# A change to a kernel

A Trainium2 kernel in raw Bass. Each change is traced through the code before it is run; then its result is given, and at the end why.

## The inputs

From the reference program:

~~~python
kernel_name = 'mk_vit_tower_cls_d1_tok_img1024_r4_459782'
~~~

The reference program's inputs, by name, type and shape:

~~~text
x: float32 [16, 96, 96, 3]
cls_tok: float32 [1, 1, 256]
L0_tok_W_proj: float32 [256, 768]
L0_tok_b_proj: float32 [256]
L0_tok_pos_emb: float32 [36, 256]
L0_attn_W_qkv: float32 [256, 768]
L0_attn_b_qkv: float32 [768]
L0_attn_W_out: float32 [256, 256]
L0_attn_b_out: float32 [256]
L0_ffn_w_red: float32 [256, 16]
L0_ffn_wg: float32 [8, 16]
L0_ffn_w1: float32 [8, 256, 1024]
L0_ffn_b1: float32 [8, 1024]
L0_ffn_w2: float32 [8, 1024, 256]
L0_ffn_b2: float32 [8, 256]
~~~

## The kernel

This version passes the check below. Parts that the changes do not touch are left out, as marked.

~~~python
from contextlib import ExitStack
import numpy as np
import concourse.bass as bass
from concourse import mybir
ALU = mybir.AluOpType
ACT = mybir.ActivationFunctionType
F32 = mybir.dt.float32
BF16 = mybir.dt.bfloat16
U32 = mybir.dt.uint32
I32 = mybir.dt.int32
AX = mybir.AxisListType
B, PATCHES, D, HEADS, DH = 16, 36, 256, 16, 16
S = PATCHES + 1
T = B * S
P = 128
NT = -(-T // P)
TP = NT * P
TAIL = T - (NT - 1) * P
PD = 768
KE = PD // P
KD = D // P
HH = HEADS // KD
HS = HH * S
PAIRS = B // 2
ROW_B = 64
ROWS = ROW_B + S
HQ = HEADS // 4
QS = HQ * S
ALLS = HEADS * S
GH = 3
CH = -(-HEADS // GH)
GS = GH * S
VW = DH + 1
VI = HEADS * VW
HALF = T // 2
HALF_T = -(-HALF // P)
E, F = 8, 1024
FT = F // P
OVF = (T + E * (P - 1)) // P - E
RING = 4
EPS = 1e-5
WARM = 6
NOROW = 1024
APART = 1024
BY_PE = 3
EARLY = 3
ROW = 2 * D + 128
ONCHIP = 2
_F = {}
# ... lines 50 to 55 left out
NF = _at
_B = {}
# ... lines 58 to 61 left out
NB = _at
PROJ_AT = {-(-min(P * (j + 1), T) // (2 * S)) - 1 + 3: j for j in range(NT)}
STEPS = max(PROJ_AT) + 1
LAST = PAIRS - 1
SPLIT = ((0, 32), (32, S))
VALUES_AT = (0, 1, 2, 2, 6)
DV = D + E
def constants():
    cf = np.zeros((P, NF), np.float32)
    p = np.arange(P)
    def put(name, v):
        a, b = _F[name]
        cf[:, a:b] = v
# ... lines 75 to 89 left out
    def putb(name, v):
        a, b = _B[name]
        cb[:, a:b] = v
# ... lines 93 to 95 left out
    putb("causal", np.tile(causal, (1, HH)))
    putb("ones", 1.0)
    putb("before", p[:, None] < p[None])
    putb("base", np.tile(APART // P * (1 + np.arange(E)), NT)[None])
    slot = np.arange(ONCHIP * P)
    iota = (APART * (1 + slot // P) + slot % P).astype(np.float32).reshape(1, ONCHIP * P)
    return cf, cb.astype(np.dtype("bfloat16")), iota
def vit_tower(nc, embed_in, places_in, b_proj, w_qkv, b_qk, b_v, w_out, w_out_t, b_out, b_out_c, wg, w_red_t, w1, b1, w2, b2,
              cf_d, cb_d, iota_d, out):
    ctx = ExitStack()
    with ctx:
        def sb(name, shape, dt=F32):
            return ctx.enter_context(nc.sbuf_tensor(name, shape, dt))
        def sem(name):
            return ctx.enter_context(nc.semaphore(name))
        slot_d = nc.dram_tensor("slot_scratch", [(E + 1) * APART, ROW], F32, kind="Internal").ap()
        of_expert = slot_d[APART:, :].rearrange("(e a) n -> a e n", a=APART)
        v_d = nc.dram_tensor("v_scratch", [TP, D], F32, kind="Internal").ap()
        cf = sb("cf", [P, NF])
        cb = sb("cb", [P, NB], BF16)
        def C(name):
            a, b = _F[name]
            return cf[:, a:b]
        def CB(name):
            a, b = _B[name]
            return cb[:, a:b]
        ident = C("ident")
        iota = sb("iota", [P, ONCHIP * P])
        pos = sb("pos", [P, NT, D])
        bproj = sb("bproj", [P, D])
# ... lines 126 to 131 left out
        bout = sb("bout", [P, D])
        b1s = sb("b1s", [P, E, FT])
        b1o = sb("b1o", [P, OVF, FT])
        b2s = sb("b2s", [P, E, D])
        b2o = sb("b2o", [P, OVF, D])
# ... lines 137 to 146 left out
        WG = wout[:, :, D:D + E]
# ... lines 148 to 156 left out
        kbd = wide[:, :].rearrange("p (c b h s) -> p c b h s", c=KD, b=B, h=HQ)
        place32 = wide[:, 0:NT * ONCHIP * P].rearrange("p (j s) -> p j s", j=NT)
        probs = sb("probs", [ROWS, 2, CH * GS])
        probst = sb("probst", [GS, 2, CH * ROWS])
# ... lines 161 to 205 left out
        def late(n):
            at[0] += n
            return early[:, at[0] - n:at[0]]
        rows = late(RING * ROW).rearrange("p (r n) -> p r n", r=RING)
        more = wide[:, NT * ONCHIP * P:NT * ONCHIP * P + (E - RING) * ROW].rearrange("p (r n) -> p r n", r=E - RING)
        gt = late(2 * FT * P).rearrange("p (b f n) -> p b f n", b=2, f=FT)
        xt = late(2 * KD * P).rearrange("p (b k n) -> p b k n", b=2, k=KD)
        yout = pos[:, 0:2, :]
        hsum = sb("hsum", [P, 2, D])
        def row_of(t):
            r = t % E
            return rows[:, r, :] if r < RING else more[:, r - RING, :]
        w1s = sb("w1s", [P, RING, KD, F])
        w2s = sb("w2s", [P, RING, FT, D])
        vrow = hz[:, :, 0:D]
        v3 = [w[0:GS, RING - 1, :, :].rearrange("p a b -> p (a b)").rearrange("p (b d) -> p b d", d=D)
              for w in (w1s, w2s)]
        ps = ctx.enter_context(nc.psum_tensor("ps", [P, 8, 512], F32))
        BP, BO, BZ = 4, 6, 7
        QK_BANK = ((3, 4, 0, 1), (7, 6, 7, 7))
        BC, BIN, BX = 3, 0, ((6, 5), (BZ, 4))
        PROJ_BANK = (BZ, BZ, BZ, 1, 2)
# ... lines 228 to 232 left out
        def o_bank(u):
            return BO if u < LAST - 1 else LAST - u
        names = """loaded_pos loaded_bproj loaded_iota pos_ready loaded_cf loaded_cb loaded_wqkv loaded_wout loaded_bqk
# ... lines 236 to 242 left out
            hot_ready keyu_ready esum_ready score_ready cum_ps place32_dve
            nil_ready slots_cleared ids_ready spread spill_cleared soon_ps soon0_ready soon1_ready count_ps count_ready hsum_ready
            xt_ps xt_ready hidden_ps gelu_ready y_ps y_ready
            meta_ready
# ... lines 247 to 254 left out
        def tile_of(t):
            b1t = b1s[:, t, :] if t < E else b1o[:, t - E, :]
            b2t = b2s[:, t, :] if t < E else b2o[:, t - E, :]
            return t % RING, b1t, b2t
        @block.sync
        def _(sp):
# ... lines 261 to 267 left out
            def load_expert(t):
                r = t % RING
                if t >= RING:
                    sp.wait_ge(q["y_ps"], t - RING + 1)
                sp.dma_start(w1s[:, r, :, :], w1[t].rearrange("(k p) f -> p k f", p=P)).then_inc(loaded_w[r], 16)
                sp.dma_start(w2s[:, r, :, :], w2[t].rearrange("(k p) d -> p k d", p=P)).then_inc(loaded_w[r], 16)
# ... lines 274 to 295 left out
            def load_rows(t):
                sp.dma_start(row_of(t), of_expert[0:P, t, :]).then_inc(gathered[t], 16)
            sp.wait_ge(q["spread"], 16 * NT)
            for t in (*range(ONCHIP, RING), *range(ONCHIP), *range(RING, E)):
                load_rows(t)
            for t in range(RING, E):
# ... lines 302 to 330 left out
        def _(act):
# ... lines 332 to 338 left out
            def save_turned(j):
                act.wait_ge(q["xnt_ps"], j + 1)
                nc.scalar.activation(xnt[:, :, j * P:(j + 1) * P],
                                     ps[:, 5 + 2 * (j % 2), 0:KD * P].rearrange("p (k n) -> p k n", k=KD),
                                     ACT.Copy).then_inc(q["xnt_ready"], 1)
            def save_values(j):
                act.wait_ge(q["vrow_ps"], j + 1)
                nc.scalar.activation(hz[:, j, 0:DV], ps[:, VALUES_AT[j], 0:DV], ACT.Copy).then_inc(q["vrow_ready"], 1)
            def second_rows(j):
                act.wait_ge(q["veps2_ready"], j + 1)
                nc.scalar.activation(hz[:, j, 0:D], ps[:, PROJ_BANK[j], 0:D], ACT.Copy)
                act.wait_ge(q["shift2_ready"], j - BY_PE + 1)
                nc.scalar.activation(hz[:, j, D:2 * D], ps[:, PROJ_BANK[j], 0:D], ACT.Identity,
                                     bias=shift2[:, j:j + 1], scale=rstd2[:, j:j + 1]).then_inc(q["z_act"], 1)
            def second_keys(a):
                act.wait_ge(q["qk_ps"], 4 * a + 2)
                for hd in range(HQ):
                    m = nc.scalar.activation(kbd[:, 1, a * B // 2:(a + 1) * B // 2, hd, :],
                                             ps[:, QK_BANK[a][1], 0:HALF].rearrange("p (b s) -> p b s", s=S),
                                             ACT.Identity, bias=bkm[:, hd:hd + 1], scale=C("kmask")[:, hd:hd + 1])
                m.then_inc(q["k1_ready"], 1)
            def second_queries(a):
                act.wait_ge(q["qk_ps"], 4 * a + 4)
                nc.scalar.activation(qt[:, 1, a * HALF:(a + 1) * HALF], ps[:, QK_BANK[a][3], 0:HALF],
                                     ACT.Identity, bias=bqs[:, 1:2], scale=DH ** -0.5).then_inc(q["q1_ready"], 1)
            def exponentials(u):
                act.wait_ge(q["shifted_ready"], u + 1)
                nc.scalar.activation(probs[:, u % 2, 0:ALLS], probs[:, u % 2, 0:ALLS], ACT.Exp).then_inc(q["probs_ready"], 1)
# ... lines 367 to 383 left out
            def save_output(u):
                act.wait_ge(q["ot_ps"], u + 1)
                for c in range(KD):
                    src = ps[:, o_bank(u), VI + c * ROWS:VI + c * ROWS + 2 * ROW_B].rearrange("p (a s) -> p a s", a=2)[:, :, 0:S]
                    nc.scalar.activation(ot[:, c, u * 2 * S:(u + 1) * 2 * S].rearrange("p (a s) -> p a s", a=2),
                                         src, ACT.Identity, bias=bv[:, c:c + 1]).then_inc(q["ot_ready"], 1)
            def save_probs(u):
                if u >= 2:
                    act.wait_ge(q["o_ps"], u - 1)
                for half in range(2):
                    act.wait_ge(q["probst_ps"], 2 * u + half + 1)
                    nc.scalar.activation(probst[:, u % 2, half * GH * ROWS:(half + 1) * GH * ROWS],
                                         ps[0:GS, BP + half, 0:GH * ROWS], ACT.Copy).then_inc(q["probst_ready"], 1)
            def weigh(j):
                act.wait_ge(q["rstd2_ready"], j + 1)
                nc.scalar.activation(elow[:, j, :], low[:, j, :], ACT.Exp, scale=rstd2[:, j:j + 1],
                                     accum_out=esum[:, j:j + 1]).then_inc(q["esum_ready"], 1)
# ... lines 401 to 414 left out
            for j in range(BY_PE, NT):
                second_rows(j)
            for t in range(ONCHIP):
                act.wait_ge(q["soon_ps"], KD * t + 1)
                nc.scalar.activation(xt[:, t, 0, :], ps[:, BX[t][0], 0:P], ACT.Copy).then_inc(q["soon0_ready"], 1)
# ... lines 420 to 424 left out
            def gelu(t):
                b1t = tile_of(t)[1]
                if t >= 2:
                    act.wait_ge(q["y_ps"], t - 1)
                for f in range(FT):
                    if f % 4 == 0:
                        act.wait_ge(q["hidden_ps"], 2 * t + f // 4 + 1)
                    nc.scalar.activation(gt[:, t % 2, f, :],
                                         ps[:, 2 * (t % 2) + f // 4, (f % 4) * P:(f % 4 + 1) * P],
                                         ACT.Gelu, bias=b1t[:, f:f + 1]).then_inc(q["gelu_ready"], 1)
# ... lines 435 to 443 left out
        def _(pe):
            def embed(k, j):
                return nc.tensor.matmul(ps[:, j, 0:D], emb[:, k, j * P:(j + 1) * P], emb[:, k, TP:TP + D],
                                        start=(k == 0), stop=(k == KE - 1))
# ... lines 448 to 482 left out
            def turn_normalised(j):
                pe.wait_ge(q["xn_ready"], j + 1)
                if j >= 2:
                    pe.wait_ge(q["xnt_ready"], j - 1)
                for k in range(KD):
                    m = nc.tensor.transpose(ps[:, 5 + 2 * (j % 2), k * P:(k + 1) * P], xn[:, j, k * P:(k + 1) * P], ident)
                m.then_inc(q["xnt_ps"], 1)
            def value_rows(j):
                pe.wait_ge(q["xnt_ready"], j + 1)
                if j < HALF_T:
                    pe.wait_ge(q["h_saved"], j + 1)
                elif j == HALF_T:
                    pe.wait_ge(q["vrow_ready"], HALF_T)
                else:
                    pe.wait_ge(q["wg_ready"], 1)
                for k in range(KD):
                    m = nc.tensor.matmul(ps[:, VALUES_AT[j], 0:DV], xnt[:, k, j * P:(j + 1) * P],
                                         wqkv[:, k, 2 * D:3 * D + E], start=(k == 0), stop=(k == KD - 1))
                m.then_inc(q["vrow_ps"], 1)
            def keys_or_queries(a, n):
                col = (D, D + P, 0, P)[n]
                for k in range(KD):
                    m = nc.tensor.matmul(ps[:, QK_BANK[a][n], 0:HALF], wqkv[:, k, col:col + P],
                                         xnt[:, k, a * HALF:(a + 1) * HALF], start=(k == 0), stop=(k == KD - 1))
                m.then_inc(q["qk_ps"], 1)
            def scores(u):
                bank = 2 * (u % 2)
                if u == 0:
                    for n in ("k0_ready", "k1_ready", "q0_ready", "q1_ready"):
                        pe.wait_ge(q[n], 1)
                if u == PAIRS // 2:
                    for n in ("k0_ready", "k1_ready", "q0_ready", "q1_ready"):
                        pe.wait_ge(q[n], 2)
                if u >= 2:
                    pe.wait_ge(q["shifted_ready"], u - 1)
                for r, a in ((0, 0), (1, 1), (0, 1), (1, 0)):
                    w = (ROW_B, S)[a]
                    rows_r = slice(r * ROW_B, (r + 1) * ROW_B)
                    nc.tensor.matmul(ps[a * ROW_B:a * ROW_B + w, bank + r, 0:2 * QS], CB("seat")[rows_r, 0:w],
                                     CB("causal")[rows_r, :], start=True, stop=False,
                                     tile_position=(r * ROW_B, a * ROW_B))
                for c in range(KD):
                    for r, a in ((0, 0), (1, 1), (0, 1), (1, 0)):
                        w = (ROW_B, S)[a]
                        t0 = (2 * u + a) * S
                        rows_r = slice(r * ROW_B, (r + 1) * ROW_B)
                        m = nc.tensor.matmul(ps[a * ROW_B:a * ROW_B + w, bank + r, c * QS:(c + 1) * QS],
                                             qt[rows_r, c, t0:t0 + w],
                                             kbd[rows_r, c, 2 * u + a, :, :].rearrange("p h s -> p (h s)"),
                                             start=False, stop=(c == KD - 1), tile_position=(r * ROW_B, a * ROW_B))
                m.then_inc(q["scores_ps"], 1)
            pe.wait_ge(q["loaded_wqkv"], 16)
            turn_normalised(0)
            turn_normalised(1)
            value_rows(0)
            turn_normalised(2)
            value_rows(1)
            value_rows(2)
            pe.wait_ge(q["h_saved"], NT)
            keys_or_queries(0, 0)
            keys_or_queries(0, 1)
            pe.wait_ge(q["vrow_ready"], HALF_T - 1)
            for j in range(HALF_T, NT):
                turn_normalised(j)
            keys_or_queries(0, 2)
            keys_or_queries(0, 3)
            for j in range(HALF_T, NT):
                value_rows(j)
            pe.wait_ge(q["loaded_cb"], 16)
            pe.wait_ge(q["pads_ready"], 1)
            scores(0)
            keys_or_queries(1, 0)
            pe.wait_ge(q["vrow_ready"], NT)
            keys_or_queries(1, 1)
            def transposed(u):
                pe.wait_ge(q["probs_ready"], u + 1)
                for half in range(2):
                    if u >= 1:
                        pe.wait_ge(q["probst_ready"], 2 * (u - 1) + half + 1)
                    for g in range(GH):
                        at = (half * GH + g) * GS
                        m = nc.tensor.transpose(ps[0:GS, BP + half, g * ROWS:(g + 1) * ROWS],
                                                probs[:, u % 2, at:at + GS], ident[0:ROWS, 0:ROWS])
                    m.then_inc(q["probst_ps"], 1)
            def attend(u):
                pe.wait_ge(q["v_ready"], u + 1)
                if u == 0:
                    pe.wait_ge(q["k1_ready"], 2)
                elif u < LAST - 1:
                    pe.wait_ge(q["ot_ready"], KD * u)
                for g in range(CH):
                    if g % GH == 0:
                        pe.wait_ge(q["probst_ready"], 2 * u + g // GH + 1)
                    n = min(GH, HEADS - g * GH) * VW
                    for a, w in ((0, ROW_B), (1, S)):
                        col = (2 * u + a) * VI + g * GH * VW
                        at = g * ROWS + a * ROW_B
                        m = nc.tensor.matmul(ps[a * ROW_B:a * ROW_B + w, o_bank(u), g * GH * VW:g * GH * VW + n],
                                             probst[:, u % 2, at:at + w], vbd[:, col:col + n], start=True, stop=True)
                m.then_inc(q["o_ps"], 1)
            def turned(u):
                pe.wait_ge(q["o_ready"], u + 1)
                for c in range(KD):
                    m = nc.tensor.transpose(ps[:, o_bank(u), VI + c * ROWS:VI + (c + 1) * ROWS],
                                            o[:, u % 2, c * P:(c + 1) * P], ident[0:ROWS, 0:ROWS])
                m.then_inc(q["ot_ps"], 1)
            def project(j):
                for k in range(KD):
                    m = nc.tensor.matmul(ps[:, PROJ_BANK[j], 0:DV], ot[:, k, j * P:(j + 1) * P], wout[:, k, :],
                                         start=(k == 0 and j < BY_PE), stop=(k == KD - 1))
                m.then_inc(q["proj_ps"], 1)
            def own_row(j):
                pe.wait_ge(q["hb_ready"], j + 1)
                pe.wait_ge(q["hg_ready"], j + 1)
                nc.tensor.matmul(ps[:, PROJ_BANK[j], 0:DV], ident, h[:, j, :], start=True, stop=False)
            def count_before(j0, j1):
                part = cum[:, j0 * E:j1 * E]
                nc.tensor.matmul(part, CB("ones"), CB("base")[:, j0 * E:j1 * E], start=True, stop=False)
                pe.wait_ge(q["hot_ready"], 1 if j0 == 0 else 2)
                for i in range(j1 - 1):
                    a = max(i + 1, j0)
                    nc.tensor.matmul(cum[:, a * E:j1 * E], CB("ones"),
                                     hotb[:, i, :].unsqueeze(1).to_broadcast([P, j1 - a, E]), start=False, stop=False)
                nc.tensor.matmul(part, CB("before"), hotb[:, j0:j1, :].rearrange("p j e -> p (j e)"),
                                 start=False, stop=True).then_inc(q["cum_ps"], 1)
            def dispatch(j):
                if j < BY_PE:
                    pe.wait_ge(q["z_pool"], j + 1)
                else:
                    pe.wait_ge(q["z_act"], j - BY_PE + 1)
                pe.wait_ge(q["place32_dve"], j + 1)
                for t in range(ONCHIP):
                    for k in range(KD):
                        m = nc.tensor.matmul(ps[:, BX[t][k], 0:P], hz[:, j, D + k * P:D + (k + 1) * P],
                                             place32[:, j, t * P:(t + 1) * P], start=(j == 0), stop=(j == NT - 1))
                        if j == NT - 1:
                            m.then_inc(q["soon_ps"], 1)
            for i in range(1, PAIRS):
                scores(i)
                if i >= 3:
                    turned(i - 3)
                transposed(i - 1)
                if i == 1:
                    pe.wait_ge(q["k0_ready"], 2)
                    keys_or_queries(1, 2)
                if i >= 2:
                    attend(i - 2)
                if i == 2:
                    pe.wait_ge(q["q0_ready"], 2)
                    keys_or_queries(1, 3)
                if i in PROJ_AT:
                    j = PROJ_AT[i]
                    if j == 0:
                        pe.wait_ge(q["loaded_wout"], 16)
                        pe.wait_ge(q["q1_ready"], 2)
                    else:
                        pe.wait_ge(q["h2_ready"], j)
                    pe.wait_ge(q["ot_ready"], KD * (i - 2))
                    project(j)
            attend(PAIRS - 2)
            turned(PAIRS - 3)
            transposed(LAST)
            turned(PAIRS - 2)
            pe.wait_ge(q["h2_ready"], 2)
            pe.wait_ge(q["lg_ready"], 2)
            pe.wait_ge(q["ot_ready"], KD * (PAIRS - 2))
            project(2)
            attend(LAST)
            pe.wait_ge(q["ot_ready"], KD * (PAIRS - 1))
            own_row(3)
            project(3)
            turned(LAST)
            own_row(4)
            count_before(0, EARLY)
            pe.wait_ge(q["ot_ready"], KD * PAIRS)
            project(4)
            pe.wait_ge(q["h2_ready"], BY_PE)
            for j in range(EARLY - 1):
                dispatch(j)
            count_before(EARLY, NT)
            dispatch(EARLY - 1)
            for j in range(NT):
                m = nc.tensor.matmul(cntp, CB("ones"), hotb[:, j, :], start=(j == 0), stop=(j == NT - 1))
            m.then_inc(q["count_ps"], 1)
            for j in range(EARLY, NT):
                dispatch(j)
            def turn_rows(t):
                pe.wait_ge(gathered[t % E], 16 * (t // E + 1))
                if t >= ONCHIP + 2:
                    pe.wait_ge(q["xt_ready"], t - ONCHIP - 1)
                for k in range(KD):
                    m = nc.tensor.transpose(ps[:, 6 + t % 2, k * P:(k + 1) * P],
                                            row_of(t)[:, D + k * P:D + (k + 1) * P], ident)
                m.then_inc(q["xt_ps"], 1)
            def hidden(t):
                r = t % RING
                pe.wait_ge(loaded_w[r], 32 * (t // RING + 1) + (32 if t >= E else 0))
                if t == 0:
                    pe.wait_ge(q["count_ready"], 1)
                if t < ONCHIP:
                    pe.wait_ge(q["soon0_ready"], t + 1)
                    pe.wait_ge(q["soon1_ready"], t + 1)
                else:
                    pe.wait_ge(q["xt_ready"], t - ONCHIP + 1)
                    pe.wait_ge(q["gelu_ready"], FT * (t - 1))
                for f in range(FT):
                    for k in range(KD):
                        m = nc.tensor.matmul(ps[:, 2 * (t % 2) + f // 4, (f % 4) * P:(f % 4 + 1) * P],
                                             w1s[:, r, k, f * P:(f + 1) * P], xt[:, t % 2, k, :],
                                             start=(k == 0), stop=(k == KD - 1))
                    if f % 4 == 3:
                        m.then_inc(q["hidden_ps"], 1)
            def down(t):
                r = t % RING
                if t >= 2:
                    pe.wait_ge(q["y_ready"], t - 1)
                for f in range(FT):
                    if t == 1 and f == FT // 2:
                        turn_rows(2)
                    pe.wait_ge(q["gelu_ready"], FT * t + f + 1)
                    m = nc.tensor.matmul(ps[:, 4 + t % 2, 0:D], gt[:, t % 2, f, :], w2s[:, r, f, :],
                                         start=(f == 0), stop=(f == FT - 1))
                m.then_inc(q["y_ps"], 1)
            hidden(0)
            hidden(1)
            down(0)
            down(1)
            turn_rows(3)
            hidden(2)
            for t in range(3, E):
                hidden(t)
                if t + 1 < E:
                    turn_rows(t + 1)
                down(t - 1)
            down(E - 1)
            pe.wait_ge(q["meta_ready"], 1)
            n = pe.value_load(meta[0:1, 2 * OVF:2 * OVF + 1], min_val=0, max_val=OVF)
            for i in range(OVF):
                with pe.If(n > i):
                    turn_rows(E + i)
                    hidden(E + i)
                    down(E + i)
        @block.vector
        def _(dve):
            chain = [0]
            def link(ins):
                chain[0] += 1
                ins.then_inc(q["dve_chain"], 1)
                dve.wait_ge(q["dve_chain"], chain[0])
            V = nc.vector
            V.memset(nil[:, 0:2 * D], 0.0).then_inc(q["blank_ready"], 1)
            dve.wait_ge(q["loaded_cf"], 16)
            dve.wait_ge(q["loaded_wg"], 16)
            link(V.tensor_tensor(wgsq[:, :], wgs[:, :], wgs[:, :], ALU.mult))
            V.tensor_reduce(wgv[:, 0:1], wgsq[:, :], AX.X, ALU.add).then_inc(q["wg_sq"], 1)
            dve.wait_ge(q["wg_norm"], 1)
            link(V.tensor_scalar(wgv[:, 2:3], wgv[:, 1:2], 1e-4, None, ALU.max))
            link(V.reciprocal(wgv[:, 3:4], wgv[:, 2:3]))
            V.tensor_scalar(wgn[:, :], wgs[:, :], wgv[:, 3:4], None, ALU.mult).then_inc(q["wgn_ready"], 1)
            def norm_stats(src, st, m, ve, j, signal):
                link(V.bn_stats(st[:, j, :], src))
                link(V.bn_aggr(m[:, j, :], st[:, j, :]))
                V.tensor_scalar(ve[:, j:j + 1], m[:, j, 1:2], EPS, None, ALU.add).then_inc(signal, 1)
            def norm_apply(dst, src, m, rs, j):
                return V.tensor_scalar(dst, src, m[:, j, 0:1], rs[:, j:j + 1], ALU.subtract, ALU.mult)
            V.memset(nil[:, 2 * D + 1:ROW], 0.0).then_inc(q["nil_ready"], 1)
            V.tensor_copy(nil[:, :].bitcast(U32)[:, 2 * D:2 * D + 1], C("norow")).then_inc(q["nil_ready"], 1)
            V.tensor_copy(hz_id, C("tok")).then_inc(q["ids_ready"], 1)
            dve.wait_ge(q["loaded_wred"], 16)
            link(V.tensor_reduce(wmean[:, 0:1], wredt[:, :], AX.X, ALU.add))
            link(V.tensor_scalar(wmean[:, 1:2], wmean[:, 0:1], -1.0 / D, None, ALU.mult))
            V.tensor_scalar(wredt[:, :], wredt[:, :], wmean[:, 1:2], None, ALU.add).then_inc(q["wred_ready"], 1)
            dve.wait_ge(q["wgnt_ps"], 1)
            V.tensor_copy(wgnt[:, :], ps[0:16, BZ, 0:E]).then_inc(q["wgnt_ready"], 1)
            dve.wait_ge(q["g_ps"], 1)
            V.tensor_copy(Gc, ps[:, BZ, 16:16 + KD * E].rearrange("p (k e) -> p k e", e=E)).then_inc(q["gc_ready"], 1)
            dve.wait_ge(q["loaded_bqk"], 16)
            V.tensor_scalar(bkm[:, :], C("kmask"), bqk[:, KD + 1:KD + 2], None, ALU.mult)
            V.tensor_scalar(bqs[:, :], bqk[:, 0:KD], DH ** -0.5, None, ALU.mult).then_inc(q["bqs_ready"], 1)
            dve.wait_ge(q["loaded_bproj"], 16)
            dve.wait_ge(q["loaded_pos"], 16)
            for j in range(NT):
                V.scalar_tensor_tensor(pos[:, j, :], bproj[:, :], C("patch")[:, j:j + 1], pos[:, j, :],
                                       ALU.mult, ALU.add).then_inc(q["pos_ready"], 1)
            for j in range(NT + 1):
                if j < NT:
                    dve.wait_ge(q["embedded"], j + 1)
                    dve.wait_ge(q["pos_ready"], j + 1)
                    V.tensor_tensor(h[:, j, 0:D], ps[:, j, 0:D], pos[:, j, :], ALU.add).then_inc(q["h_saved"], 1)
                    dve.wait_ge(q["h_saved"], j + 1)
                    norm_stats(h[:, j, 0:D], stats, mv, veps, j, q["veps_ready"])
                if j:
                    dve.wait_ge(q["rstd_ready"], j)
                    norm_apply(xn[:, j - 1, :], h[:, j - 1, 0:D], mv, rstd, j - 1).then_inc(q["xn_ready"], 1)
            def first_keys(a):
                dve.wait_ge(q["qk_ps"], 4 * a + 1)
                for hd in range(HQ):
                    m = V.tensor_scalar(kbd[:, 0, a * B // 2:(a + 1) * B // 2, hd, :],
                                        ps[:, QK_BANK[a][0], 0:HALF].rearrange("p (b s) -> p b s", s=S),
                                        bqk[:, KD:KD + 1], C("kmask")[:, hd:hd + 1], ALU.add, ALU.mult)
                m.then_inc(q["k0_ready"], 1)
            def first_queries(a):
                dve.wait_ge(q["qk_ps"], 4 * a + 3)
                V.tensor_scalar(qt[:, 0, a * HALF:(a + 1) * HALF], ps[:, QK_BANK[a][2], 0:HALF],
                                DH ** -0.5, bqs[:, 0:1], ALU.mult, ALU.add).then_inc(q["q0_ready"], 1)
            def softmax_top(u):
                s3 = ps[0:ROWS, 2 * (u % 2):2 * (u % 2) + 2, 0:2 * QS].rearrange("p r (h s) -> p r h s", s=S)
                dve.wait_ge(q["scores_ps"], u + 1)
                link(V.tensor_reduce(negmax[:, u % 2, :].rearrange("p (r h) -> p r h", r=2), s3, AX.X, ALU.max, negate=True))
                if u >= 2:
                    dve.wait_ge(q["probst_ps"], 2 * (u - 1))
                V.tensor_tensor(probs[:, u % 2, 0:ALLS].rearrange("p (r h s) -> p r h s", r=2, s=S), s3,
                                negmax[:, u % 2, :].rearrange("p (r h) -> p r h", r=2).unsqueeze(3)
                                .to_broadcast([ROWS, 2, HH, S]), ALU.add).then_inc(q["shifted_ready"], 1)
            def own_logits(j):
                dve.wait_ge(q["proj_ps"], j + 1)
                src = ps[:, PROJ_BANK[j], D:DV]
                if j < BY_PE:
                    dve.wait_ge(q["hg_ready"], j + 1)
                    V.tensor_tensor(lg[:, j, :], src, hG[:, j, :], ALU.add).then_inc(q["lg_ready"], 1)
                else:
                    V.tensor_copy(lg[:, j, :], src).then_inc(q["lg_ready"], 1)
            def second_norm(j):
                dve.wait_ge(q["proj_ps"], j + 1)
                src = ps[:, PROJ_BANK[j], 0:D]
                if j < BY_PE:
                    dve.wait_ge(q["hb_ready"], j + 1)
                    V.tensor_tensor(hz[:, j, 0:D], src, h[:, j, 0:D], ALU.add).then_inc(q["h2_ready"], 1)
                    dve.wait_ge(q["h2_ready"], j + 1)
                    src = hz[:, j, 0:D]
                norm_stats(src, stats2, mv2, veps2, j, q["veps2_ready"])
            def choose(j0, j1):
                shape = [P, j1 - j0, E]
                over_e = lambda ap: ap[:, j0:j1].unsqueeze(2).to_broadcast(shape)
                of = slice(j0, j1)
                dve.wait_ge(q["lg_ready"], j1)
                link(V.tensor_reduce(lmax[:, of], lg[:, of, :], AX.X, ALU.max))
                link(V.tensor_tensor(low[:, of, :], lg[:, of, :], over_e(lmax), ALU.subtract))
                link(V.scalar_tensor_tensor(prio[:, of, :].rearrange("p j e -> p (j e)"),
                                            low[:, of, :].rearrange("p j e -> p (j e)"), 0.0,
                                            C("revval")[:, j0 * E:j1 * E], ALU.is_equal, ALU.mult))
                link(V.tensor_reduce(best[:, of], prio[:, of, :], AX.X, ALU.max))
                V.tensor_tensor(hotb[:, of, :], C("revidx").unsqueeze(1).to_broadcast(shape), over_e(best), ALU.is_equal)\
                    .then_inc(q["hot_ready"], 1)
            def keys(part, j0, j1):
                dve.wait_ge(q["hot_ready"], part + 1)
                dve.wait_ge(q["cum_ps"], part + 1)
                link(V.tensor_tensor(rtmp[:, j0:j1, :], cum[:, j0 * E:j1 * E].rearrange("p (j e) -> p j e", e=E),
                                     hotb[:, j0:j1, :], ALU.mult))
                link(V.tensor_reduce(key[:, j0:j1], rtmp[:, j0:j1, :], AX.X, ALU.add))
            def places(j0, j1):
                for j in range(j0, j1):
                    V.tensor_scalar(place32[:, j, :], iota[:, :], key[:, j:j + 1], None, ALU.is_equal)\
                        .then_inc(q["place32_dve"], 1)
            def scores_of(j0, j1):
                dve.wait_ge(q["esum_ready"], j1)
                V.reciprocal(hz_score[:, j0:j1], esum[:, j0:j1]).then_inc(q["score_ready"], 1)
            def weighted(u):
                o3 = ps[0:ROWS, o_bank(u), 0:VI].rearrange("p (h w) -> p h w", w=VW)
                dve.wait_ge(q["o_ps"], u + 1)
                link(V.reciprocal(rsum[:, u % 2, :], o3[:, :, DH:VW].rearrange("p h w -> p (h w)")))
                if u >= 2:
                    dve.wait_ge(q["ot_ps"], u - 1)
                V.tensor_tensor(o[:, u % 2, :].rearrange("p (h w) -> p h w", w=DH), o3[:, :, 0:DH],
                                rsum[:, u % 2, :].unsqueeze(2).to_broadcast([ROWS, HEADS, DH]), ALU.mult)\
                    .then_inc(q["o_ready"], 1)
            dve.wait_ge(q["wg_ps"], 1)
            V.tensor_copy(WG, wg_ps)
            V.tensor_copy(bo[:, :], bo_ps).then_inc(q["wg_ready"], 1)
            dve.wait_ge(q["bqs_ready"], 1)
            first_keys(0)
            first_queries(0)
            softmax_top(0)
            first_keys(1)
            for i in range(1, PAIRS):
                softmax_top(i)
                if i == 1:
                    first_queries(1)
                if i >= 2:
                    weighted(i - 2)
                if i == 2:
                    V.tensor_tensor(std[:, :], veps[:, :], rstd[:, :], ALU.mult)
                    dve.wait_ge(q["vrow_ready"], NT)
                if 3 <= i:
                    V.scalar_tensor_tensor(hG[:, i - 3, :], xg[:, i - 3, :], std[:, i - 3:i - 2], bo[:, :], ALU.mult, ALU.add)\
                        .then_inc(q["hg_ready"], 1)
                if i == 5:
                    own_logits(0)
                    second_norm(0)
            weighted(PAIRS - 2)
            own_logits(1)
            second_norm(1)
            own_logits(2)
            choose(0, EARLY)
            weighted(LAST)
            second_norm(2)
            dve.wait_ge(q["loaded_iota"], 16)
            keys(0, 0, EARLY)
            places(0, EARLY)
            own_logits(3)
            second_norm(3)
            own_logits(4)
            choose(EARLY, NT)
            second_norm(4)
            keys(1, EARLY, NT)
            places(EARLY, NT)
            V.tensor_copy(keyu[:, :], key[:, :]).then_inc(q["keyu_ready"], 1)
            dve.wait_ge(q["count_ps"], 1)
            V.tensor_copy(cnt[:, :], cntp).then_inc(q["count_ready"], 1)
            scores_of(0, EARLY)
            for t in range(ONCHIP):
                dve.wait_ge(q["soon_ps"], KD * (t + 1))
                V.tensor_copy(xt[:, t, 1, :], ps[:, BX[t][1], 0:P]).then_inc(q["soon1_ready"], 1)
            scores_of(EARLY, NT)
            dve.wait_ge(q["count_ready"], 1)
            def overflow():
                link(V.tensor_tensor(over[:, :, :], cnt[:, :].unsqueeze(2).to_broadcast([P, E, OVF]),
                                     C("thr").unsqueeze(1).to_broadcast([P, E, OVF]), ALU.is_gt))
                link(V.tensor_reduce(novf[:, :], over[:, :, :], AX.X, ALU.add))
                link(V.tensor_tensor(pre[:, :, :], C("tri").rearrange("p (a b) -> p a b", b=E),
                                     novf[:, :].unsqueeze(1).to_broadcast([P, E, E]), ALU.mult))
                link(V.tensor_reduce(incl[:, :], pre[:, :, :], AX.X, ALU.add))
                link(V.tensor_tensor(tcmp[:, :, :], incl[:, :].unsqueeze(1).to_broadcast([P, OVF, E]),
                                     C("tilenum").unsqueeze(2).to_broadcast([P, OVF, E]), ALU.is_le))
                link(V.tensor_reduce(teid[:, :], tcmp[:, :, :], AX.X, ALU.add))
                V.tensor_scalar(meta[:, 0:OVF], teid[:, :], float(E - 1), None, ALU.min)
                V.tensor_copy(meta[:, 2 * OVF:2 * OVF + 1], incl[:, E - 1:E])
                link(V.tensor_tensor(obefore[:, :, :], tcmp[:, :, :], novf[:, :].unsqueeze(1).to_broadcast([P, OVF, E]), ALU.mult))
                link(V.tensor_reduce(obase[:, :], obefore[:, :, :], AX.X, ALU.add))
                link(V.scalar_tensor_tensor(orow[:, :], teid[:, :], float(APART), C("tilerow"), ALU.mult, ALU.add))
                link(V.scalar_tensor_tensor(orow[:, :], obase[:, :], -float(P), orow[:, :], ALU.mult, ALU.add))
                V.tensor_scalar(meta[:, OVF:2 * OVF], orow[:, :], float((E + 1) * APART - P), None, ALU.min)\
                    .then_inc(q["meta_ready"], 1)
            def rows_turned(t):
                dve.wait_ge(q["xt_ps"], t - ONCHIP + 1)
                dve.wait_ge(q["hidden_ps"], 2 * (t - 1))
                V.tensor_copy(xt[:, t % 2, :, :],
                              ps[:, 6 + t % 2, 0:D].rearrange("p (k n) -> p k n", k=KD))\
                    .then_inc(q["xt_ready"], 1)
            def result(t):
                b2t = tile_of(t)[2]
                score = row_of(t)[:, 2 * D + 1:2 * D + 2]
                dve.wait_ge(gathered[t % E], 16 * (t // E + 1))
                V.scalar_tensor_tensor(hsum[:, t % 2, :], b2t, score, row_of(t)[:, 0:D],
                                       ALU.mult, ALU.add).then_inc(q["hsum_ready"], 1)
                dve.wait_ge(q["hsum_ready"], t + 1)
                dve.wait_ge(q["y_ps"], t + 1)
                if t >= 2:
                    dve.wait_ge(scattered[t % 2], 16 * (t // 2))
                V.scalar_tensor_tensor(yout[:, t % 2, :], ps[:, 4 + t % 2, 0:D], score,
                                       hsum[:, t % 2, :], ALU.mult, ALU.add).then_inc(q["y_ready"], 1)
            overflow()
            dve.wait_ge(q["loaded_b2"], 16 * E // 2)
            rows_turned(2)
            rows_turned(3)
            result(0)
            result(1)
            for t in range(3, E):
                if t + 1 < E:
                    rows_turned(t + 1)
                result(t - 1)
            result(E - 1)
            dve.wait_ge(q["meta_ready"], 1)
            n = dve.value_load(meta[0:1, 2 * OVF:2 * OVF + 1], min_val=0, max_val=OVF)
            for i in range(OVF):
                with dve.If(n > i):
                    rows_turned(E + i)
                    result(E + i)
        @block.gpsimd
        def _(pool):
            pool.memset(qt[:, :, T:TP], 0.0)
            pool.memset(hz[:, :, 2 * D + 2:ROW], 0.0)
            pool.memset(ot[:, :, T:TP], 0.0)
            pool.memset(probs[:, :, ALLS:CH * GS], 0.0).then_inc(q["pads_ready"], 1)
            pool.memset(vbd[:, :], 0.0).then_inc(q["v_zeroed"], 1)
            pool.wait_ge(q["loaded_cf"], 16)
            pool.wait_ge(q["wg_sq"], 1)
            pool.tensor_tensor(wgv[:, 1:2], wgv[:, 0:1], C("pow")[0:E, 1:2], ALU.pow).then_inc(q["wg_norm"], 1)
            for j in range(NT):
                pool.wait_ge(q["veps_ready"], j + 1)
                pool.tensor_tensor(rstd[:, j:j + 1], veps[:, j:j + 1], C("pow")[:, 0:1], ALU.pow)\
                    .then_inc(q["rstd_ready"], 1)
            pool.wait_ge(q["xn_ready"], NT)
            pool.wait_ge(q["v_zeroed"], 1)
            pool.tensor_copy(
                vbd[:, :].rearrange("p (a h w) -> p a h w", a=PAIRS, w=VW)[:, :, :, DH],
                C("vmask")[0:GS, :].unsqueeze(1).to_broadcast([GS, PAIRS, 2 * HEADS])).then_inc(q["v_zeroed"], 1)
            pool.wait_ge(q["loaded_bout"], 16)
            for j in range(NT):
                pool.wait_ge(q["xn_ready"], j + 1)
                pool.tensor_tensor(h[:, j, 0:D], h[:, j, 0:D], bout[:, :], ALU.add).then_inc(q["hb_ready"], 1)
            pool.wait_ge(q["v_zeroed"], 2)
            for u in range(PAIRS):
                g = u // (PAIRS // 2)
                b0 = 2 * u - g * PAIRS
                pool.wait_ge(loaded_v[g], 16 * GH * len(SPLIT))
                pool.tensor_tensor(
                    vbd[:, 2 * u * VI:2 * (u + 1) * VI].rearrange("p (h w) -> p h w", w=VW)[:, :, 0:DH],
                    v3[g][:, b0:b0 + 2, :].rearrange("p a (h w) -> p (a h) w", w=DH),
                    C("vmask")[0:GS, :].unsqueeze(2).to_broadcast([GS, 2 * HEADS, DH]), ALU.mult).then_inc(q["v_ready"], 1)
            for j in range(NT):
                pool.wait_ge(q["veps2_ready"], j + 1)
                pool.tensor_tensor(rstd2[:, j:j + 1], veps2[:, j:j + 1], C("pow")[:, 0:1], ALU.pow)\
                    .then_inc(q["rstd2_ready"], 1)
                pool.wait_ge(q["rstd2_ready"], j + 1)
                if j < BY_PE:
                    pool.wait_ge(q["h2_ready"], j + 1)
                    pool.tensor_scalar(hz[:, j, D:2 * D], hz[:, j, 0:D], mv2[:, j, 0:1], rstd2[:, j:j + 1],
                                       ALU.subtract, ALU.mult).then_inc(q["z_pool"], 1)
                else:
                    pool.tensor_scalar(shift2[:, j:j + 1], mv2[:, j, 0:1], rstd2[:, j:j + 1], -1.0, ALU.mult, ALU.mult)\
                        .then_inc(q["shift2_ready"], 1)
            def spread(j):
                n = P if j < NT - 1 else TAIL
                pool.indirect_dma_start(slot_d, bass.IndirectOffsetOnAxis(keyu[0:n, j:j + 1], 0), hz[0:n, j, :], None,
                                        bounds_check=(E + 1) * APART - 1, oob_is_err=False).then_inc(q["spread"], 16)
            def scatter(t):
                pool.wait_ge(q["y_ready"], t + 1)
                pool.indirect_dma_start(out, bass.IndirectOffsetOnAxis(row_of(t).bitcast(U32)[:, 2 * D:2 * D + 1], 0), yout[:, t % 2, :], None,
                                        bounds_check=T - 1, oob_is_err=False).then_inc(scattered[t % 2], 16)
            pool.wait_ge(q["ids_ready"], 1)
            pool.wait_ge(q["slots_cleared"], 16)
            pool.wait_ge(q["keyu_ready"], 1)
            for j in range(NT):
                pool.wait_ge(q["score_ready"], 1 if j < EARLY else 2)
                if j >= BY_PE:
                    pool.wait_ge(q["z_act"], j - BY_PE + 1)
                spread(j)
            for t in range(E):
                scatter(t)
            pool.wait_ge(q["meta_ready"], 1)
            n = pool.value_load(meta[0:1, 2 * OVF:2 * OVF + 1], min_val=0, max_val=OVF)
            with pool.If(n > 0):
                pool.wait_ge(q["spill_cleared"], 16 * OVF)
                for j in range(NT):
                    spread(j)
            for i in range(OVF):
                with pool.If(n > i):
                    scatter(E + i)
                    pool.wait_ge(scattered[i % 2], 16 * ((E + i) // 2 + 1))
_OUT = ((B, S, D), "float32")
def kernel(**inputs):
    import concourse.bacc as _bacc
    from concourse.bass_utils import run_bass_kernel_spmd as _run
    a = {n: np.ascontiguousarray(v) for n, v in inputs.items()}
    x = a["x"].reshape(B, 6, 16, 6, 16, 3).transpose(2, 4, 5, 0, 1, 3).reshape(PD, B, PATCHES)
    emb = np.zeros((PD, TP + D), np.float32)
    emb[:, :T].reshape(PD, B, S)[:, :, 1:] = x
    emb[:, TP:] = a["L0_tok_W_proj"].T
    rows = np.concatenate([a["cls_tok"].reshape(1, D), a["L0_tok_pos_emb"]])
    places = np.zeros((TP, D), np.float32)
    places[:T] = np.tile(rows, (B, 1))
    order = np.arange(HEADS).reshape(2, KD, HQ).transpose(1, 0, 2).reshape(-1)
    order = (order[:, None] * DH + np.arange(DH)[None]).reshape(-1)
    order = np.concatenate([order, D + order, 2 * D + np.arange(D)])
    bqkv = a["L0_attn_b_qkv"][order].reshape(3 * KD, P)
    cf, cb, iota = constants()
    arrays = {
        "embed_in": emb.reshape(KE, P, TP + D),
        "places": places.reshape(NT, P, D).transpose(1, 0, 2),
        "b_proj": a["L0_tok_b_proj"],
        "w_qkv": a["L0_attn_W_qkv"][:, order],
        "b_qk": bqkv[0:2 * KD].T,
        "b_v": bqkv[2 * KD:].T,
        "w_out": a["L0_attn_W_out"],
        "w_out_t": a["L0_attn_W_out"].T,
        "b_out": a["L0_attn_b_out"],
        "b_out_c": a["L0_attn_b_out"].reshape(KD, P).T,
        "wg": a["L0_ffn_wg"],
        "w_red_t": a["L0_ffn_w_red"].T,
        "w1": a["L0_ffn_w1"],
        "b1": a["L0_ffn_b1"].reshape(E, FT, P).transpose(2, 0, 1),
        "w2": a["L0_ffn_w2"],
        "b2": a["L0_ffn_b2"],
        "const_f32": cf,
        "const_bf16": cb,
        "const_iota": iota,
    }
    arrays = {n: np.ascontiguousarray(v) for n, v in arrays.items()}
    nc = _bacc.Bacc("TRN2", target_bir_lowering=False, num_devices=1)
    args = [nc.dram_tensor(n, v.shape, mybir.dt.from_np(v.dtype), kind="ExternalInput").ap() for n, v in arrays.items()]
    out = nc.dram_tensor("out", [T, D], F32, kind="ExternalOutput").ap()
    vit_tower(nc, *args, out)
    r = _run(nc, [arrays], core_ids=[0])
    return r.results[0]["out"].reshape(_OUT[0])
~~~

## The check

Each version is built for the chip and then run in the instruction-level simulator with its race detector on. The run must end, and the outputs must be finite and agree with the reference within bounds. A version can fail by a data race, a semaphore race, a deadlock, NaN or inf, wrong values, a read of memory that it has not written, or a refusal by the build. The simulator fills memory that was never written with NaN and refuses most reads of bytes that still belong to an earlier tile.

## Change 1, to the kernel above

~~~diff
--- before.py
+++ after.py
@@ -697,24 +697,15 @@
                 if t >= 2:
                     pe.wait_ge(q["y_ready"], t - 1)
                 for f in range(FT):
-                    if t == 1 and f == FT // 2:
-                        turn_rows(2)
                     pe.wait_ge(q["gelu_ready"], FT * t + f + 1)
                     m = nc.tensor.matmul(ps[:, 4 + t % 2, 0:D], gt[:, t % 2, f, :], w2s[:, r, f, :],
                                          start=(f == 0), stop=(f == FT - 1))
                 m.then_inc(q["y_ps"], 1)
-            hidden(0)
-            hidden(1)
-            down(0)
-            down(1)
-            turn_rows(3)
-            hidden(2)
-            for t in range(3, E):
+            for t in range(E):
                 hidden(t)
-                if t + 1 < E:
+                if ONCHIP <= t + 1 < E:
                     turn_rows(t + 1)
-                down(t - 1)
-            down(E - 1)
+                down(t)
             pe.wait_ge(q["meta_ready"], 1)
             n = pe.value_load(meta[0:1, 2 * OVF:2 * OVF + 1], min_val=0, max_val=OVF)
             for i in range(OVF):
@@ -933,15 +924,10 @@
                                        hsum[:, t % 2, :], ALU.mult, ALU.add).then_inc(q["y_ready"], 1)
             overflow()
             dve.wait_ge(q["loaded_b2"], 16 * E // 2)
-            rows_turned(2)
-            rows_turned(3)
-            result(0)
-            result(1)
-            for t in range(3, E):
-                if t + 1 < E:
+            for t in range(E):
+                if ONCHIP <= t + 1 < E:
                     rows_turned(t + 1)
-                result(t - 1)
-            result(E - 1)
+                result(t)
             dve.wait_ge(q["meta_ready"], 1)
             n = dve.value_load(meta[0:1, 2 * OVF:2 * OVF + 1], min_val=0, max_val=OVF)
             for i in range(OVF):
~~~

### Trace

1. The hunks, in order.
   - PE `down(t)`: `turn_rows(2)`, formerly issued half-way through `down(1)`, is removed.
   - PE main loop: formerly `hidden(0), hidden(1), down(0), down(1), ...`, now `hidden(t)`, `turn_rows(t+1)` when 2 <= t+1 < 8, then `down(t)`. It touches banks 0-3 (hidden), 4-5 (y), 6-7 (turned rows) and semaphores `hidden_ps`, `xt_ps`, `y_ps`.
   - DVE main loop: formerly `rows_turned(2), rows_turned(3), result(0), result(1), ...`, now `rows_turned(t+1)` then `result(t)`. It touches `xt`, `hsum`, `yout`, `xt_ready`, `y_ready`.

2. New order on each queue.
   - PE: h0, d0, h1, turn2, d1, h2, turn3, d2, ..., h6, turn7, d6, h7, d7.
   - DVE: r0, rt2, r1, rt3, r2, ..., rt7, r6, r7.
   - Each function still runs once per t, in ascending t, so the k-th increment of each semaphore keeps its meaning.

3. Can the queues block each other on the first trips?
   - `hidden(0)` needs `soon0_ready` 1 and `soon1_ready` 1, which come from ACT and DVE before their main loops.
   - `down(0)` needs `gelu_ready` 1..8, from `gelu(0)`, which needs `hidden_ps` 1 and 2.
   - DVE `result(0)` needs `y_ps` 1. `rows_turned(2)` needs `xt_ps` 1 and `hidden_ps` 2; `turn_rows(2)` comes after `hidden(1)` with no wait on DVE's `result`.
   - `hidden(2)` needs `xt_ready` 1 and `gelu_ready` 8. Both can arrive, so no cycle here.

4. Middle and last trips.
   - At t=4, `hidden(4)` needs `xt_ready` 3, given by `rows_turned(4)`. On DVE that stands after `result(2)`, which needs `y_ps` 3 from `down(2)`, already issued on PE.
   - `turn_rows(5)` needs `xt_ready` 2. `down(4)` needs `y_ready` 3, from `result(2)`.
   - `result(2)` also needs `scattered[0]` 16, from Pool's `scatter(0)` after `y_ready` 1.
   - At t=7 `hidden(7)` needs `xt_ready` 6, from `rows_turned(7)`, which follows `result(5)` (`y_ps` 6). `down(7)` needs `y_ready` 6.
   - SP's `load_expert(4)` needs `y_ps` 1. No deadlock appears.

5. `xt` reuse: `rows_turned(t)` writes `xt[:, t % 2]`, last read by `hidden(t-2)`. Its wait `hidden_ps >= 2 * (t - 1)` covers hidden tiles 0..t-2: 2 for t=2, 4 for t=3. Closed by that wait. Banks 0-3 likewise: `hidden(t)` waits `gelu_ready >= FT * (t - 1)`, all gelus through tile t-2.

6. Banks 6 and 7: `BX = ((6, 5), (BZ, 4))` with BZ=7, so dispatch leaves tile 0 in banks 6 and 5 and tile 1 in banks 7 and 4. ACT reads banks 6 and 7 with `soon0_ready`. `turn_rows(2)` writes bank 6 after `hidden(1)`, whose `soon0_ready >= 2` has passed, so both ACT reads are done. Later turns t >= 4 wait on `xt_ready >= t - 3`, the read of the same bank two tiles earlier. Closed.

7. Banks 4 and 5: `down(t)` writes `ps[:, 4 + t % 2, 0:D]`. `down(0)` writes bank 4, columns 0..255, with `start=(f == 0)`. Bank 4 holds dispatch tile 1, k=1, `ps[:, BX[1][1], 0:P]`, columns 0..127. Its reader is DVE, t=1: `V.tensor_copy(xt[:, t, 1, :], ps[:, BX[t][1], 0:P]).then_inc(q["soon1_ready"], 1)`, the increment to 2. Does anything hold `down(0)` until this read completes?
   - Before the change `hidden(1)` stood before `down(0)` on PE, and its `pe.wait_ge(q["soon1_ready"], t + 1)` with t=1 demanded 2.
   - After the change only `hidden(0)` stands before `down(0)`; it demands `soon1_ready` 1. The wait for 2 has moved behind `down(0)`.

8. Other paths to that order.
   - `down(0)` itself: `t >= 2` is false, so no `y_ready` wait. It waits `gelu_ready` 1..8, incremented by ACT.
   - `gelu(0)` waits only `hidden_ps`, a PE semaphore.
   - ACT's `soon0` copies wait `soon_ps`, also PE.
   - `count_ready` 1 comes from DVE earlier than both soon copies. `soon1_ready` 1 is DVE's t=0 copy, and says nothing about the next DVE instruction, which still waits `soon_ps` 4.
   - `loaded_w[0]` is a weight DMA; no printed wait ties it to the second copy.
   - The ACT lines 420 to 424 are left out; no printed line there waits on `soon1_ready`. So nothing shown orders the DVE read of bank 4 before PE's write.

9. What the overlap means. The write and the read share the same bytes (partitions 0-127, bank 4, columns 0..127), one by TensorE and one by VectorE. The Trainium skill's PSUM page states that the hardware does not arbitrate between two engines on one bank and quadrant, and asks for a semaphore guard by bank. In timing, 16 matmuls of `hidden(0)` and a gelu probably leave DVE enough time to finish, so values may well come out right; but that is timing, not order, and a race detector looks for order.

10. Bank 5: DVE's t=0 copy reads it; `down(1)` stands behind `soon1_ready` 2. Closed. `result(t)` versus `down(t+2)`: `y_ready >= t + 1` closes it. `gt[:, t % 2]`: `gelu(t)` waits `y_ps >= t - 1`, so `down(t-2)` is done. Closed.

11. `hsum` and `yout` keep their waits: `hsum_ready`, `y_ps`, and `scattered[t % 2]` at 16 * (t // 2). The conditional tiles still start with `turn_rows(8)` waiting `xt_ready` 5, met. No new name, shape or operand appears, so the build has nothing new to refuse, and no wait can be met by a different increment.

12. Weighing: deadlock, semaphore faults and reads of unwritten memory find no support. The one open place is bank 4: `down(0)`'s first matmul against DVE's copy for on-chip tile 1, unordered on every schedule since the only wait for `soon1_ready` 2 now comes later on PE. The forecast is a reported data race, with wrong values improbable before it.

Verdict before the run: it fails with a data race (chance of passing: 6 in 100).

### Result

The version failed with a data race.

~~~text
PsumBankConflict: PSUM bank conflict (core 0): PE WRITE(ps) and the earlier DVE READ(ps) both use PSUM bank 4, partitions 0-31, and nothing orders them: the earlier instruction is DVE instruction #143 and engine PE is only synchronized with DVE instructions through #142.
Prior Instruction I-1949 : DVE TensorCopy wait:S[soon_ps]>=4 out=[dt.float32@early_set+4992:[[5376, 128], [1, 128]]] in=[dt.float32@ps_set+2048:[[4096, 128], [1, 128]]]  update:S[soon1_ready]++1
Current Instruction I-1185 :  PE Matmult wait:S[gelu_ready]>=1 out=[dt.float32@ps_set+2048:[[4096, 128], [1, 256]]] in=[dt.float32@w2s_set:[[8192, 128], [1, 256]], dt.float32@early_set+2560:[[5376, 128], [1, 128]]] start_tensor_calc=True stop_tensor_calc=False tile_size=(128, 128) tile_position=(0, 0) 
~~~

## Trying a fix

Step 7 found it. Current I-1185 is the first matmul of `down(0)`, ps offset 2048, bank 4; prior I-1949, DVE instruction #143, is the `soon1_ready` copy after `soon_ps` 4. PE knows DVE only through #142, so `down(0)` itself needs `soon1_ready` 2.

~~~diff
--- before.py
+++ after.py
@@ -697,4 +697,6 @@
                 if t >= 2:
                     pe.wait_ge(q["y_ready"], t - 1)
+                if t == 0:
+                    pe.wait_ge(q["soon1_ready"], ONCHIP)
                 for f in range(FT):
                     pe.wait_ge(q["gelu_ready"], FT * t + f + 1)
~~~

`soon1_ready` reaches 2 only when DVE's second copy has read bank 4, so every matmul of `down(0)` comes after it. That copy needs only `soon_ps` 4, which PE's dispatches gave earlier, so no cycle forms. Bank 5 stays covered by `hidden(1)`, banks 6 and 7 by its `soon0_ready` wait. The remaining risk is a second conflict that the first one hid, likely only in left-out ACT or SP lines. Chance of passing: 91 in 100.

The patched version passed the check.

The run confirms that waiting for `soon1_ready` 2 ahead of `down(0)` removes the reported conflict and that no second fault shows in the simulator; the patched version was not run on a chip. The patch cures the fault and keeps the new loops, giving up any overlap of `down(0)` with the copy. `soon_ps` 4 is the copy's only wait of its own. `scores_of(0, EARLY)`, which waits for `esum_ready` 3, stands ahead of both copies on DVE, so its wait has passed once `hidden(0)` has seen `soon1_ready` 1. Asking for 2 in `hidden(0)` would also do, with more order.

## Why change 1 failed

The deciding rule is that accesses of TensorE and VectorE to one PSUM bank and quadrant need an order made by a semaphore; the Trainium skill's PSUM page says the hardware does not arbitrate between them. Before the change, `hidden(1)` stood ahead of `down(0)` and its wait supplied that order. On a chip the copy would likely finish during the hidden matmuls and the first gelu, but nothing guarantees it (not run).

The trace in hindsight. The forecast was right, and by the real cause. Step 7 decided it: it noticed that the wait for `soon1_ready` 2 had moved behind `down(0)`. Step 8 searched the other paths to that order. It rested partly on left-out ACT lines; the message settles that doubt. Step 9's view that DVE would probably finish in time is a timing guess that no run shows. The patched version, which adds one wait, settles for the simulator the deadlock, `xt`, bank 5 to 7 and `yout` checks of steps 3 to 6, 10 and 11.

To carry over. When a loop is reordered so that one stage runs before another, list the waits held in the stage that moved later and check which of them also guarded a PSUM bank or a buffer that the earlier stage now uses.
